# A change to a kernel

A Trainium2 kernel in raw Bass. Each change is traced through the code before it is run; then its result is given, and at the end why.

## The inputs

The reference program's inputs, by name, type and shape:

~~~text
L0_attn_x: float32 [16, 256, 128]
L0_attn_w_qkv: float32 [384, 128]
L0_attn_b_qkv: float32 [384]
L0_attn_w_o: float32 [128, 128]
L0_attn_b_o: float32 [128]
L0_ffn_Wqkv: float32 [384, 128]
L0_ffn_bqkv: float32 [384]
L0_ffn_Wo: float32 [128, 128]
L0_ffn_bo: float32 [128]
L0_ffn_g1: float32 [128]
L0_ffn_be1: float32 [128]
L0_ffn_g2: float32 [128]
L0_ffn_be2: float32 [128]
L0_ffn_Wg: float32 [8, 128]
L0_ffn_W1: float32 [8, 128, 512]
L0_ffn_b1: float32 [8, 512]
L0_ffn_W2: float32 [8, 512, 128]
L0_ffn_b2: float32 [8, 128]
~~~

## The kernel

This version passes the check below. Parts that the changes do not touch are left out, as marked.

~~~python
from contextlib import ExitStack
import concourse.bass as bass
from concourse import mybir
F32 = mybir.dt.float32
BF16 = mybir.dt.bfloat16
I32 = mybir.dt.int32
ALU = mybir.AluOpType
ACT = mybir.ActivationFunctionType
AX = mybir.AxisListType
P = 128
B1, L1 = 16, 256
H1, C1 = 16, 8
SCALE1 = 1.0 / float(P) ** 0.5
EPS = 1e-5
NT = B1 * L1 // P
HALF = 8
SLOTS = 4
EARLY = 8
LAST = B1 - 1
PRING = 8
def count(value):
    return max(value, 0) if isinstance(value, int) else value
def first_layer(nc, x, w_qkv, b_qkv, w_o, b_o, ident, identh, minus_half, xs, out, kept, loads2, loaded2, w, loads,
                loaded):
    with ExitStack() as ctx:
        def sb(name, shape, dt=F32):
            return ctx.enter_context(nc.sbuf_tensor(name, shape, dt))
        def pb(name, shape, dt=F32):
            return ctx.enter_context(nc.psum_tensor(name, shape, dt))
        def sem(name):
            return ctx.enter_context(nc.semaphore(name))
# ... lines 32 to 73 left out
        S = {n: sem(n) for n in names}
        x_t = x.rearrange("b (p c) d -> p b c d", p=P)
        pieces = ((0, 1), (1, 2), (2, 4), (4, B1))
        def fits(i, d):
            return 0 <= i + d <= LAST
        def piece(b):
            return next(k for k, (lo, hi) in enumerate(pieces) if lo <= b < hi)
        turns = {}
        def turn(*name):
            turns[name] = (len(turns) % 2, len(turns) // 2)
# ... lines 84 to 95 left out
        def place(h):
            return (0, 32 * (h % 4), h // 4) if h < 12 else (1, 32 * (h % 4), 0)
        def keys(b, h, rows, cols):
            tile, at, i = place(h)
            m = b % SLOTS
            return km[at:at + rows, m, i, cols] if tile == 0 else kraw[at:at + rows, m, 1, cols]
        def bank_of(b, h):
            if b < LAST:
                return psB[:, (16 * b + h) % 3, :]
            return psB[:, h % 5, :] if h % 5 < 3 else psA[:, h % 5 - 3, :]
        def queries(b, h, rows, cols):
            tile, at, _ = place(h)
            return q[at:at + rows, b % SLOTS, tile, cols]
        block = ctx.enter_context(nc.Block())
        @block.tensor
        def _(pe):
            T = nc.tensor
            def begin(*name):
                bank, before = turns[name]
                pe.wait_ge(S[f"free{bank}"], before)
                return bank
# ... lines 117 to 131 left out
            def prep_x(b):
                bank = begin("xT", b)
                pe.wait_ge(S["xn_ok"], b + 1)
                for c in range(2):
                    last = T.transpose(misc[bank][:, c * P:(c + 1) * P], xn[:, b % 2, c, :], ident[:, :])
                last.then_inc(S[f"full{bank}"], 1)
            def prep_qk(b, k, t):
                if t == 0:
                    made, n = turns[("xT", b)]
                    pe.wait_ge(S[f"free{made}"], n + 1)
                    begin("qk"[k], b)
                bank, _ = turns[("qk"[k], b)]
                made = T.matmul(misc[bank][:, t * L1:(t + 1) * L1], wqk[:, k, t, :], xnT[:, b % 2, :], start=True,
                                stop=True)
                if t == 1:
                    made.then_inc(S[f"full{bank}"], 1)
            def token_major(lhs, k, bank):
                for c in range(2):
                    last = T.matmul(misc[bank][:, c * P:(c + 1) * P], lhs[:, c * P:(c + 1) * P], wvo[:, k, :],
                                    start=True, stop=True)
                last.then_inc(S[f"full{bank}"], 1)
            def prep_v(b):
                bank = begin("v", b)
                token_major(xnT[:, b % 2, :], 0, bank)
# ... lines 156 to 183 left out
            def attend(b, quad):
                pe.wait_ge(S["b_free"], 16 * b + 4 * quad + 4)
                if quad == 0:
                    pe.wait_ge(S["v_ok"], b + 1)
                if quad % 2 == 0:
                    pe.wait_ge(S["o_ev"], 2 * b + quad // 2)
                for c in range(2):
                    for j in range(4):
                        last = T.matmul(psO[32 * j:32 * j + 32, (quad % 2) * L1:(quad % 2 + 1) * L1],
                                        v32[:, b % SLOTS, c, 4 * quad + j, :], pr[:, (4 * quad + j) % PRING, c, :],
                                        start=(c == 0), stop=(c == 1))
                last.then_inc(S["av_done"], 1)
            def max_rows(b, hf):
                bank = begin("max", b, hf)
                pe.wait_ge(S["a_free"], 16 * b + 8 * hf + 8)
                for c in range(2):
                    last = T.transpose(misc[bank][0:HALF, c * P:(c + 1) * P],
                                       nmax[:, b % 2, c, hf * HALF:(hf + 1) * HALF], ident[:, :])
                last.then_inc(S[f"full{bank}"], 1)
            def heads_to_tokens(b, hf):
                bank = begin("tokens", b, hf)
                pe.wait_ge(S["o_ev"], 2 * b + hf + 1)
                for c in range(2):
                    for k in range(2):
                        last = T.transpose(misc[bank][:, (2 * c + k) * P:(2 * c + k + 1) * P],
                                           osb[:, hf, k * L1 + c * P:k * L1 + (c + 1) * P], ident[:, :])
                last.then_inc(S[f"full{bank}"], 1)
            def heads_T(b):
                for hf in range(2):
                    made, n = turns[("tokens", b, hf)]
                    pe.wait_ge(S[f"free{made}"], n + 1)
                bank = begin("heads", b)
                for c in range(2):
                    last = T.transpose(misc[bank][:, c * P:(c + 1) * P], on[:, c, :], ident[:, :])
                last.then_inc(S[f"full{bank}"], 1)
            def project(b):
                made, n = turns[("heads", b)]
                pe.wait_ge(S[f"free{made}"], n + 1)
                bank = begin("out", b)
                token_major(onT, 1, bank)
# ... lines 224 to 281 left out
        def _(dve):
            V = nc.vector
            def ln_stats(kind, b, src, dst):
                for c in range(2):
                    V.bn_stats(st[kind][:, c, :], src[:, c, :]).then_inc(S[f"stats{kind}"], 1)
                for c in range(2):
                    dve.wait_ge(S[f"stats{kind}"], 2 * b + c + 1)
                    last = V.bn_aggr(dst[:, c, :], st[kind][:, c, :])
                last.then_inc(S[f"aggr{kind}"], 1)
            def stats_x(b):
                dve.wait_ge(S[f"ld_x{piece(b)}"], 16)
                dve.wait_ge(S["aggr0"], b)
                ln_stats(0, b, x_all[:, 2 * b:2 * b + 2, :], mv_x[:, 2 * b:2 * b + 2, :])
            def keys_in(b):
                bank, before = turns[("k", b)]
                dve.wait_ge(S[f"full{bank}"], before + 1)
                dve.wait_ge(S["b_full"], count(16 * (b - SLOTS + 1)))
                dve.wait_ge(S["km_ok"], count(b - SLOTS + 1))
                V.tensor_tensor(kraw[:, b % SLOTS, :, :], misc[bank][:, :].rearrange("p (t l) -> p t l", t=2),
                                b_cols[:, 2:4].unsqueeze(2).broadcast_to([P, 2, L1]), ALU.add
                                ).then_inc(S[f"free{bank}"], 1)
                dve.wait_ge(S[f"free{bank}"], before + 1)
                dve.sem_inc(S["k_ok"])
            def residual(b):
                bank, before = turns[("out", b)]
                dve.wait_ge(S[f"full{bank}"], before + 1)
                dve.wait_ge(S["xnb_ok"], b + 1)
                dve.wait_ge(S["x1_ok"], b)
                V.tensor_tensor(out=r1[:, :, :], in0=misc[bank][:, 0:2 * P].rearrange("p (c d) -> p c d", c=2),
                                in1=xnb_all[:, 2 * b:2 * b + 2, :], op=ALU.add).then_inc(S[f"free{bank}"], 1)
            def residual_stats(b):
                bank, before = turns[("out", b)]
                dve.wait_ge(S[f"free{bank}"], before + 1)
                ln_stats(1, b, r1, mv_r)
            def maxima(b, n):
                h = n ^ 2
                dve.wait_ge(S["a_full"], 16 * b + n + 1)
                if n % 8 == 0 and b >= 2:
                    bank, before = turns[("max", b - 2, n // 8)]
                    dve.wait_ge(S[f"full{bank}"], before + 1)
                V.tensor_reduce(nmax[:, b % 2, :, h], psA[:, n % 2, :].rearrange("p (c m) -> p c m", c=2),
                                AX.X, ALU.max, negate=True).then_inc(S["a_free"], 1)
# ... lines 324 to 392 left out
        def _(act):
            A = nc.scalar
            def ready(*name):
                bank, before = turns[name]
                act.wait_ge(S[f"full{bank}"], before + 1)
                return bank
            def turned_x(b):
                if b >= 2:
                    made, n = turns[("v", b - 2)]
                    act.wait_ge(S[f"full{made}"], n + 1)
                bank = ready("xT", b)
                A.activation(xnT[:, b % 2, :], misc[bank][:, 0:L1], ACT.Copy).then_inc(S[f"free{bank}"], 1)
            def queries_in(b):
                bank = ready("q", b)
                act.wait_ge(S["b_full"], count(16 * (b - SLOTS + 1)))
                for t in range(2):
                    last = A.activation(q[:, b % SLOTS, t, :], misc[bank][:, t * L1:(t + 1) * L1], ACT.Identity,
                                        bias=b_cols[:, t:t + 1])
                    last.then_inc(S["q_ok"], 1)
                act.wait_ge(S["q_ok"], 2 * b + 2)
                act.sem_inc(S[f"free{bank}"])
            def values_in(b):
                bank = ready("v", b)
                act.wait_ge(S["av_done"], count(4 * (b - SLOTS + 1)))
                A.activation(v32[:, b % SLOTS, :, :, 0:C1],
                             misc[bank][:, 0:2 * P].rearrange("p (a h c) -> p a h c", a=2, c=C1),
                             ACT.Copy).then_inc(S[f"free{bank}"], 1)
                _, before = turns[("v", b)]
                act.wait_ge(S[f"free{bank}"], before + 1)
                act.sem_inc(S["v_ok"])
            def max_rows(b, hf):
                act.wait_ge(S[f"mrow{hf}"], 32 * b)
                bank = ready("max", b, hf)
                A.activation(mT[:, hf, :], misc[bank][0:HALF, 0:L1], ACT.Copy).then_inc(S[f"free{bank}"], 1)
            def out_rows(b, hf):
                act.wait_ge(S["av_done"], 4 * b + 2 * hf + 2)
                if b >= 1:
                    ready("tokens", b - 1, hf)
                A.activation(osb[:, hf, :], psO[:, :], ACT.Copy).then_inc(S["o_ev"], 1)
            def exponentials(b, h):
                act.wait_ge(S["b_full"], 16 * b + h + 1)
                if h % 4 == 0:
                    act.wait_ge(S["av_done"], count(4 * b + h // 4 - 1))
                A.activation(pr[:, h % PRING, :, :].rearrange("p c l -> p (c l)"), bank_of(b, h), ACT.Exp,
                             scale=SCALE1).then_inc(S["b_free"], 1)
# ... lines 438 to 483 left out
        def _(pool):
            G = nc.gpsimd
# ... lines 486 to 498 left out
            def ln_scale(kind, b, mv):
                step = f"ln{kind}_step"
                pool.wait_ge(S[f"aggr{kind}"], b + 1)
                G.tensor_scalar(ve[kind][:, :], mv[:, :, 1], EPS, None, ALU.add).then_inc(S[step], 1)
                G.tensor_scalar(nm[kind][:, :], mv[:, :, 0], -1.0, None, ALU.mult).then_inc(S[step], 1)
                pool.wait_ge(S[step], (3 + kind) * b + 1)
                G.tensor_tensor(rs[kind][:, :], ve[kind][:, :], minus_half[:, :], ALU.pow).then_inc(S[step], 1)
                pool.wait_ge(S[step], (3 + kind) * b + 3)
            def norm_x(b):
                pool.wait_ge(S["xn_ok"], b)
                ln_scale(0, b, mv_x[:, 2 * b:2 * b + 2, :])
                if b >= 2:
                    bank, before = turns[("xT", b - 2)]
                    pool.wait_ge(S[f"full{bank}"], before + 1)
                for c in range(2):
                    last = G.tensor_scalar(xn[:, b % 2, c, :], x_all[:, 2 * b + c, :], nm[0][:, c:c + 1],
                                           rs[0][:, c:c + 1], ALU.add, ALU.mult)
                last.then_inc(S["xn_ok"], 1)
            def add_bo(b):
                pool.wait_ge(S["xn_ok"], b + 1)
                G.tensor_tensor(xnb_all[:, 2 * b:2 * b + 2, :], xn[:, b % 2, :, :],
                                bo_row[:, :].unsqueeze(1).broadcast_to([P, 2, P]), ALU.add).then_inc(S["xnb_ok"], 1)
            def spread(b):
                pool.wait_ge(S["k_ok"], b + 1)
                pool.wait_ge(S["b_full"], count(16 * (b - SLOTS + 1)))
                G.tensor_tensor(km[:, b % SLOTS, :, :],
                                kraw[:, b % SLOTS, 0, :].unsqueeze(1).broadcast_to([P, 3, L1]),
                                rows_of[:, :].unsqueeze(2).broadcast_to([P, 3, L1]), ALU.mult).then_inc(S["km_ok"], 1)
            def add_attention(b):
                ln_scale(1, b, mv_r)
                for c in range(2):
                    last = G.tensor_scalar(nr[:, c, :], r1[:, c, :], nm[1][:, c:c + 1], rs[1][:, c:c + 1],
                                           ALU.add, ALU.mult)
                last.then_inc(S["ln1_step"], 1)
                pool.wait_ge(S["ln1_step"], 4 * b + 4)
                G.tensor_tensor(x_all[:, 2 * b:2 * b + 2, :], nr[:, :, :], x_all[:, 2 * b:2 * b + 2, :],
                                ALU.add).then_inc(S["x1_ok"], 1)
            def iteration(i):
                if fits(i, 3):
                    norm_x(i + 3)
                    add_bo(i + 3)
                if fits(i, -2):
                    add_attention(i - 2)
                if fits(i, 2):
                    spread(i + 2)
            b1_of = w["b1T"][:, :].rearrange("p (e f) -> p e f", f=NF)
            def bias_part(f):
                to = w["part"] if f else w["bias"]
                pool.wait_ge(loaded, 16 * len(loads))
                pool.wait_ge(S["bias_ok"], f)
                G.tensor_tensor(to[:, :].rearrange("p (e d) -> p e d", d=P),
                                w["w2"][:, f, :].rearrange("p (e d) -> p e d", d=P),
                                b1_of[:, :, f:f + 1].broadcast_to([P, NE, P]), ALU.mult
                                ).then_inc(S["part_ok" if f else "bias_ok"], 1)
            def bias_sum(f):
                pool.wait_ge(S["part_ok"], f)
                pool.wait_ge(S["bias_ok"], f)
                G.tensor_tensor(w["bias"][:, :], w["bias"][:, :], w["part"][:, :], ALU.add).then_inc(S["bias_ok"], 1)
            def bias_rest():
                pool.wait_ge(S["bias_ok"], NF)
                G.tensor_tensor(w["bias"][0:1, :], w["bias"][0:1, :], w["b2r"][:, :], ALU.add)
                G.tensor_scalar(w["nb1T"][:, :], w["b1T"][:, :], -1.0, None, ALU.mult)
                G.memset(w["ones"][:, :], 1.0)
# ... lines 562 to 584 left out
            def load_x(k):
                lo, hi = pieces[k]
                sp.dma_start(x_all[:, 2 * lo:2 * hi, :].rearrange("p (b c) d -> p b c d", c=2),
                             x_t[:, lo:hi, :, :]).then_inc(S[f"ld_x{k}"], 16)
            def max_rows(b, hf):
                bank, before = turns[("max", b, hf)]
                sp.wait_ge(S[f"free{bank}"], before + 1)
                for k in range(2):
                    tile, row = ((0, 24), (0, 25), (0, 26), (1, 24))[2 * hf + k]
                    sp.dma_start(q[row:P:32, b % SLOTS, tile, :],
                                 mT[4 * k:4 * k + 4, hf, :]).then_inc(S[f"mrow{hf}"], 16)
            def x1_over(b):
                sp.wait_ge(S["x1_ok"], b + 1)
                sp.dma_start(xs[(L1 // 32) * b:(L1 // 32) * (b + 1), :, :].rearrange("p j d -> p (j d)"),
                             x_all[:, 2 * b:2 * b + 2, :].rearrange("p c d -> p (c d)")).then_inc(S["stored"], 16)
            def x1_out(b):
                sp.dma_start(out[b * L1:(b + 1) * L1, :].rearrange("(p c) d -> p c d", p=P),
                             x_all[:, 2 * b:2 * b + 2, :]).then_inc(kept, 16)
            def iteration(i):
                if fits(i, 0):
                    max_rows(i, 1)
                if fits(i, -3):
                    x1_over(i - 3)
                    x1_out(i - 3)
                if fits(i, 1):
                    max_rows(i + 1, 0)
# ... lines 611 to 635 left out
NSTEP = NT // 2
NE, DF = 8, 512
NS = (B1 * L1 + NE * (P - 1)) // P
REGION = NT * P + P
LAST_ROW = NE * REGION + (NS - NT) * P
YROW = P + 16
NPAD = NE + NS - NT
CHUNK = 8
CHUNKS = ((0, 8), (8, 8), (16, 8), (24, 4), (28, 4))
SORT_AT = {12: 0, 16: 1, 20: 2, 22: 3}
SEND_AT = {13: (0, 0, 2), 14: (0, 2, 2), 15: (0, 4, 2), 16: (0, 6, 2), 17: (1, 0, 2), 18: (1, 2, 2), 19: (1, 4, 2),
           20: (1, 6, 2), 21: (2, 0, 2), 22: (2, 2, 6), 23: (3, 0, 4)}
def attention_parameters(nc, ctx, w):
    Wqkv, bqkv, Wo, bo, g1, be1, Wg = w
    u_nat = ctx.enter_context(nc.sbuf_tensor("u_nat", [P, 4, P], F32))
    wg_nat = ctx.enter_context(nc.sbuf_tensor("wg_nat", [NE, P], F32))
    u_col = ctx.enter_context(nc.sbuf_tensor("u_col", [P, 3], F32))
    rows = ctx.enter_context(nc.sbuf_tensor("rows", [P, 3, P], F32))
    loads = [(u_nat[:, 0:3, :], Wqkv.rearrange("(k p) d -> p k d", p=P)), (u_nat[:, 3, :], Wo), (wg_nat[:, :], Wg)]
    loads += [(u_col[:, k:k + 1], bqkv[k * P:(k + 1) * P].rearrange("(p o) -> p o", o=1)) for k in range(3)]
    loads += [(rows[:, k, :], row.partition_broadcast(P)) for k, row in enumerate((bo, g1, be1))]
    return (u_nat, wg_nat, u_col, rows), loads
def second_attention(nc, parameters, loaded2, loads2, ident, identh, minus_half, xs, y_all, logits, w, loaded, loads,
                     y_sorted, slots, slot_i, base, sorting, sent, zeros, pad_i, padded):
    u_nat, wg_nat, u_col, rows = parameters
    with ExitStack() as ctx:
        def sb(name, shape, dt=F32):
            return ctx.enter_context(nc.sbuf_tensor(name, shape, dt))
        def pb(name):
            return ctx.enter_context(nc.psum_tensor(name, [P, 512], F32))
        uT = sb("uT", [P, 4, P])
        wgT = sb("wgT", [P, NE])
        before = sb("before", [P, P])
# ... lines 669 to 711 left out
        SUMS = L1 + 2 * NE
# ... lines 713 to 722 left out
        S = {n: ctx.enter_context(nc.semaphore("l2_" + n)) for n in names}
        def has(t, lag):
            return not isinstance(t, int) or 0 <= t - lag < NSTEP
        def pipeline(iteration):
            def run():
                for t in range(NSTEP + 8):
                    iteration(t, t % 4)
            return run
        def late(t):
            return t >= NSTEP
        block = ctx.enter_context(nc.Block())
        @block.tensor
        def _(pe):
            T = nc.tensor
# ... lines 737 to 742 left out
            def sums(k):
                n = CHUNKS[k][1] * NE
                pe.wait_ge(S["consts"], 2)
                pe.wait_ge(S["mine_ok"], k + 1)
                pe.wait_ge(S["sums_read"], k)
                flat = mine[:, 0:CHUNKS[k][1], :].rearrange("p j e -> p (j e)")
                T.matmul(psAL[:, SUMS:SUMS + n], before[:, :], flat, start=True, stop=True)
                T.matmul(psAL[:, SUMS + n:SUMS + 2 * n], every[:, :], flat, start=True,
                         stop=True).then_inc(S["sums_full"], 1)
# ... lines 752 to 833 left out
        def _(dve):
            V = nc.vector
            dve.wait_ge(loaded2, 16 * len(loads2))
            def make_mask():
                V.tensor_reduce(same[:, :], ident[:, :].rearrange("p (s r) -> p r s", r=8), AX.X,
                                ALU.add).then_inc(S["same_ok"], 1)
                dve.wait_ge(S["same_ok"], 1)
                V.tensor_scalar(mask[:, :].rearrange("p (s r) -> p s r", r=8),
                                same[:, :].unsqueeze(1).broadcast_to([P, S2, 8]), -1.0, 1e30, ALU.add,
                                ALU.mult).then_inc(S["mask_ok"], 1)
            def norm_x(i, n):
                dve.wait_ge(S["xn2_ok"], count(i))
                for c in range(2):
                    V.bn_stats(st_x[:, c, :], xs_flat[:, bass.ds(i * L1 + c * P, P)]).then_inc(S["xst"], 1)
                for c in range(2):
                    dve.wait_ge(S["xst"], count(2 * i + c + 1))
                    dve.sem_inc(S["passed"])
                    last = V.bn_aggr(mv_x[:, c, :], st_x[:, c, :])
                last.then_inc(S["xagg"], 1)
            def apply_x(i, n):
                dve.wait_ge(S["xrs_ok"], count(i + 1))
                dve.wait_ge(S["xnb2_ok"], count(i - 1))
                dve.wait_ge(S["xy_full"], count(i - 1))
                for c in range(2):
                    last = V.tensor_scalar(x2n[:, n, c, :], xs_flat[:, bass.ds(i * L1 + c * P, P)],
                                           nm_x[:, c:c + 1], rs_x[:, c:c + 1], ALU.add, ALU.mult)
                last.then_inc(S["xn2_ok"], 1)
            def maxima(i, c):
                dve.wait_ge(S["s_full"], count(2 * i + c + 1))
                V.tensor_reduce(nmax2[:, c, :], psS[c][:, :].rearrange("p (h k) -> p h k", h=H2), AX.X,
                                ALU.max, negate=True).then_inc(S["m_step"], 1)
                dve.wait_ge(S["m_step"], count(2 * i + c + 1))
                dve.wait_ge(S["p_ok"], count(8 * (i - 1) + 4 * c + 4))
                V.tensor_scalar(nbias[:, c, :], nmax2[:, c, :], SCALE2, None,
                                ALU.mult).then_inc(S["max_ok"], 1)
            Z = CHUNK // 2
            sorts = [0]
            def sort_step(instruction):
                sorts[0] += 1
                instruction.then_inc(S["sorting"], 1)
                dve.wait_ge(S["sorting"], sorts[0])
# ... lines 875 to 909 left out
            def finish_y(i, n, t):
                dve.wait_ge(S["yln_step"], 3 * i + 2)
                V.tensor_tensor(yg[:, :, :], yn[:, :, :], rows[:, 1:2, :].broadcast_to([P, 2, P]),
                                ALU.mult).then_inc(S["yln_step"], 1)
                dve.wait_ge(S["yln_step"], 3 * i + 3)
                dve.wait_ge(S["xy_full"], t)
                dve.wait_ge(S["y_kept"], count(i - 1))
                V.tensor_tensor(yout[:, n, :, :], yg[:, :, :], rows[:, 2:3, :].broadcast_to([P, 2, P]),
                                ALU.add).then_inc(S["y_ok"], 1)
# ... lines 919 to 968 left out
                        last = V.bn_aggr(mv_y[:, n, c, :], st_y[:, c, :])
                    last.then_inc(S["yagg"], 1)
                if has(t, 8):
                    dve.wait_ge(S["al_full"], count(t - 3))
                    if has(t, 4):
                        dve.wait_ge(S["att_ok"], count(t - 3))
                    dve.sem_inc(S["passed"])
                    V.tensor_copy(logits[:, bass.ds((t - 8) * 2, 2), :],
                                  psAL[:, L1:L1 + 2 * NE].rearrange("p (c e) -> p c e", c=2)).then_inc(S["lg_ok"], 1)
                if t in SORT_AT:
                    find(SORT_AT[t])
            pipeline(iteration)()
            mark(len(CHUNKS) - 1)
            find(len(CHUNKS) - 1)
            V.tensor_copy(pad_i[:, :], base[:, :]).then_inc(S["pads_ok"], 1)
            steps = [0]
            def step(instruction):
                steps[0] += 1
                instruction.then_inc(S["tail"], 1)
                dve.wait_ge(S["tail"], steps[0])
            Y = NE // 2
            V.memset(ends[0][:, 0:Y], 0.0)
            V.memset(ends[1][:, 0:Y], 0.0)
            dve.wait_ge(S["start_ok"], 1)
            V.tensor_scalar(full[:, :], number[:, 0:NT], float(P), None, ALU.mult)
            step(V.tensor_tensor(total[:, :], base[:, :], start[:, :], ALU.subtract))
            step(V.tensor_tensor(more[:, :, :], total[:, :].unsqueeze(2).broadcast_to([P, NE, NT]),
                                 full[:, :].unsqueeze(1).broadcast_to([P, NE, NT]), ALU.is_gt))
            step(V.tensor_reduce(ends[0][:, Y:], more[:, :, :], AX.X, ALU.add))
            V.tensor_scalar(hop[:, :], ends[0][:, Y:], -float(P), float(REGION), ALU.mult, ALU.add)
            for k in range(3):
                a, b = ends[k % 2], ends[1 - k % 2]
                step(V.tensor_tensor(b[:, Y:], a[:, Y:], a[:, Y - 2 ** k:Y + NE - 2 ** k], ALU.add))
            end = ends[1]
            step(V.tensor_tensor(past[:, :, :], end[:, Y:].unsqueeze(1).broadcast_to([P, NS, NE]),
                                 number[:, 0:NS].unsqueeze(2).broadcast_to([P, NS, NE]), ALU.is_le))
            step(V.tensor_tensor(hops[:, :, :], past[:, :, :], hop[:, :].unsqueeze(1).broadcast_to([P, NS, NE]),
                                 ALU.mult))
            step(V.tensor_reduce(row[:, :], hops[:, :, :], AX.X, ALU.add))
            step(V.scalar_tensor_tensor(out=row[:, :], in0=number[:, 0:NS], scalar=float(P), in1=row[:, :],
                                        op0=ALU.mult, op1=ALU.add))
            V.tensor_copy(row_i[:, :], row[:, :]).then_inc(S["rows_ok"], 1)
            step(V.tensor_reduce(owner[:, :], past[:, :, :], AX.X, ALU.add))
            step(V.tensor_scalar(owner[:, :], owner[:, :], float(NE - 1), None, ALU.min))
            V.tensor_scalar(w1_i[:, :], owner[:, :], float(DF), None, ALU.mult).then_inc(S["owner_ok"], 1)
            V.tensor_scalar(w2_i[:, :], owner[:, :], float(P), None, ALU.mult).then_inc(S["owner_ok"], 1)
            V.tensor_scalar(b1_i[:, :], owner[:, :], float(DF // P), None, ALU.mult).then_inc(S["owner_ok"], 1)
        @block.scalar
        def _(act):
            A = nc.scalar
            act.wait_ge(loaded2, 16 * len(loads2))
            act.wait_ge(S["wT_full"], 1)
            A.activation(uT[:, :, :].rearrange("p k d -> p (k d)"), psS[0][:, :], ACT.Copy).then_inc(S["wT_ok"], 1)
            A.activation(wgT[:, :], psS[1][:, 0:NE], ACT.Copy).then_inc(S["wT_ok"], 1)
            def exponentials(i, n, c):
                act.wait_ge(S["max_ok"], count(2 * i + c + 1))
                act.wait_ge(S["pt_full"], count(2 * (i - 2) + c + 1))
                for h in range(H2):
                    A.activation(prob[:, n, c, h, :], psS[c][:, h * P:(h + 1) * P], ACT.Exp,
                                 bias=nbias[:, c, h:h + 1], scale=SCALE2,
                                 accum_out=den[:, n, c, h:h + 1]).then_inc(S["p_ok"], 1)
            def iteration(t, m):
                if has(t, 1):
                    act.wait_ge(S["q_zero"], 1)
                    act.wait_ge(S["qk_full"], count(t))
                    act.wait_ge(S["s_full"], count(2 * (t - 1) - 2))
                    act.wait_ge(S["k_ok"], count(t))
                    for h in range(H2):
                        mine = slice(C2 * h, C2 * h + C2)
                        last = A.activation(qT2[mine, (m - 1) % 2, h, :], psQK[mine, 0:L1], ACT.Identity,
                                            bias=u_col[mine, 0:1])
                    last.then_inc(S["q_ok"], 1)
                if has(t, 4):
                    i = t - 4
                    for c in range(2):
                        act.wait_ge(S["pt_full"], count(2 * i + c + 1))
                        act.wait_ge(S["al_full"], count(i))
                        A.activation(probT[:, c, :], psP[c][:, :], ACT.Copy).then_inc(S["pt_ok"], 1)
                if has(t, 0) or has(t, 7):
                    act.wait_ge(S["xy_full"], count(t + 1))
                    act.wait_ge(S["vo_full"], count(min(t - 1, NSTEP) if isinstance(t, int) else t - 1))
                    act.wait_ge(S["al_full"], count(t - 4))
                    lo, hi = (0 if has(t, 0) else L1), (2 * L1 if has(t, 7) else L1)
                    A.activation(xy[:, m % 2, lo:hi], psXY[:, lo:hi], ACT.Copy).then_inc(S["xy_read"], 1)
                if has(t, 1):
                    act.wait_ge(S["vo_full"], count(t))
                    act.wait_ge(S["al_full"], count(t - 4))
                    A.activation(v2[:, (m - 1) % 4, :, :].rearrange("p c d -> p (c d)"), psVO[:, 0:L1],
                                 ACT.Copy).then_inc(S["v2_ok"], 1)
                if has(t, 2):
                    exponentials(t - 2, m % 2, 0)
                if has(t, 4):
                    act.wait_ge(S["al_full"], count(t - 3))
                    act.wait_ge(S["vo_full"], count(t))
                    A.activation(attT[:, :], psAL[:, 0:L1], ACT.Identity, bias=u_col[:, 2:3]
                                 ).then_inc(S["att_ok"], 1)
                if has(t, 2):
                    exponentials(t - 2, m % 2, 1)
            pipeline(iteration)()
            act.wait_ge(S["zeros_ok"], 1)
            act.wait_ge(S["pads_ok"], 1)
            for e in range(0, NE, 2):
                r = act.value_load(pad_i[0:1, e:e + 1], min_val=0, max_val=LAST_ROW - P)
                act.dma_start(y_sorted[bass.ds(r, P), :], zeros[:, e, :]).then_inc(padded, 16)
        @block.gpsimd
        def _(pool):
            G = nc.gpsimd
            pool.wait_ge(loaded2, 16 * len(loads2))
            def blank_rows():
                G.memset(zeros[:, :, :], 0.0).then_inc(S["ids_ok"], 1)
                pool.wait_ge(S["ids_ok"], 1)
                G.iota(zeros[:, :, P:P + 1].bitcast(I32), [[1, NPAD]], base=B1 * L1, channel_multiplier=NPAD
                       ).then_inc(S["zeros_ok"], 1)
            def token_numbers():
                G.memset(y_all[:, :, P:], 0.0).then_inc(S["ids_ok"], 1)
                pool.wait_ge(S["ids_ok"], 2)
                G.iota(y_all[:, :, P:P + 1].bitcast(I32), [[1, NT]], base=0, channel_multiplier=NT
                       ).then_inc(S["ids_ok"], 1)
                pool.wait_ge(S["ids_ok"], 3)
            def sort_constants():
                for e in range(NE):
                    G.memset(pref[:, e:e + 1], float(NE - e))
                    G.memset(base[:, e:e + 1], float(e * REGION))
                for k in range(2):
                    G.memset(run[k][:, 0:CHUNK // 2, :], 0.0)
                G.memset(every[:, :], 1.0).then_inc(S["consts"], 1)
                pool.wait_ge(S["consts"], 1)
                G.affine_select(out=before[:, :], in_=every[:, :], compare_op=ALU.is_gt, fill=0.0, base=0,
                                pattern=[[1, P]], channel_multiplier=-1).then_inc(S["consts"], 1)
            def scale_of(agg, step, i, mv, ve, nm, rs):
                pool.wait_ge(S[agg], count(i + 1))
                pool.sem_inc(S["passed"])
                G.tensor_scalar(ve[:, :], mv[:, :, 1], EPS, None, ALU.add).then_inc(S[step], 1)
                G.tensor_scalar(nm[:, :], mv[:, :, 0], -1.0, None, ALU.mult).then_inc(S[step], 1)
                pool.wait_ge(S[step], count(2 * i + 2))
                return G.tensor_tensor(rs[:, :], ve[:, :], minus_half[:, :], ALU.pow)
            def ready_x(i, n):
                scale_of("xagg", "xstep", i, mv_x, ve_x, nm_x, rs_x).then_inc(S["xrs_ok"], 1)
            def add_bo(i, n):
                pool.wait_ge(S["xn2_ok"], count(i + 1))
                G.tensor_tensor(y_all[:, bass.ds(i * 2, 2), 0:P], x2n[:, n, :, :],
                                rows[:, 0:1, :].broadcast_to([P, 2, P]), ALU.add).then_inc(S["xnb2_ok"], 1)
            def send(k, first, n):
                lo, size = CHUNKS[k]
                pool.wait_ge(S["slots_ok"], k + 1)
                pool.wait_ge(S["y_kept"], (lo + size) // 2)
                for j in range(lo + first, lo + first + n):
                    G.indirect_dma_start(y_sorted, bass.IndirectOffsetOnAxis(slot_i[:, j:j + 1], 0), y_all[:, j, :],
                                         None).then_inc(sent, 16)
            def finish_y(i, n, t):
                pool.wait_ge(S["yln_step"], 3 * i + 2)
                G.tensor_tensor(yg[:, :, :], yn[:, :, :], rows[:, 1:2, :].broadcast_to([P, 2, P]),
                                ALU.mult).then_inc(S["yln_step"], 1)
                pool.wait_ge(S["yln_step"], 3 * i + 3)
                pool.wait_ge(S["xy_full"], t)
                pool.wait_ge(S["y_kept"], count(i - 1))
                G.tensor_tensor(yout[:, n, :, :], yg[:, :, :], rows[:, 2:3, :].broadcast_to([P, 2, P]),
                                ALU.add).then_inc(S["y_ok"], 1)
            def iteration(t, m):
                if has(t, 0):
                    ready_x(t, m % 2)
                if isinstance(t, int) and t == 0:
                    G.memset(qT2[:, :, :, :], 0.0).then_inc(S["q_zero"], 1)
                if has(t, 0):
                    add_bo(t, m % 2)
                if isinstance(t, int) and 1 <= t <= 3:
                    (blank_rows, token_numbers, sort_constants)[t - 1]()
                if isinstance(t, int) and t == 17:
                    for k in range(40):
                        G.memset(number[:, k:k + 1], float(k))
                    for e in range(NE):
                        last = G.memset(start[:, e:e + 1], float(e * REGION))
                    last.then_inc(S["start_ok"], 1)
                if has(t, 6):
                    i, n = t - 6, m % 2
                    if late(t):
                        pool.wait_ge(S["yln_step"], 3 * i)
                    scale_of("yagg", "ystep", i, mv_y[:, n, :, :], ve_y, nm_y, rs_y).then_inc(S["yln_step"], 1)
                    pool.wait_ge(S["yln_step"], 3 * i + 1)
                    pool.sem_inc(S["passed"])
                    for c in range(2):
                        last = G.tensor_scalar(yn[:, c, :], r2[:, n, c, :], nm_y[:, c:c + 1], rs_y[:, c:c + 1],
                                               ALU.add, ALU.mult)
                    last.then_inc(S["yln_step"], 1)
                    if not late(t):
                        finish_y(i, n, t)
                if t in SEND_AT:
                    send(*SEND_AT[t])
            pipeline(iteration)()
            send(len(CHUNKS) - 1, 0, CHUNKS[-1][1])
        @block.sync
        def _(sp):
            sp.wait_ge(S["zeros_ok"], 1)
            sp.dma_start(y_sorted[NE * REGION:LAST_ROW, :].rearrange("(p n) d -> p (n d)", p=P),
                         zeros[:, NE:, :].rearrange("p n d -> p (n d)")).then_inc(padded, 16)
            sp.wait_ge(S["pads_ok"], 1)
            for e in range(1, NE, 2):
                r = sp.value_load(pad_i[0:1, e:e + 1], min_val=0, max_val=LAST_ROW - P)
                sp.dma_start(y_sorted[bass.ds(r, P), :], zeros[:, e, :]).then_inc(padded, 16)
NF = DF // P
RING = 24
WRING = 8
SIZES = [4] * 8 + [3, 2, 2]
FIRST = [sum(SIZES[:g]) for g in range(len(SIZES))]
GROUPS = len(SIZES)
def expert_weights(nc, ctx, w):
    W1, b1, W2, b2, g2, be2 = w
    t = {"w1": [P, NE * DF], "w2": [P, NF, NE * P], "b2r": [1, NE * P], "g2r": [P, P], "be2r": [P, P],
         "nb1T": [P, NE * NF], "b1T": [P, NE * NF], "bias": [P, NE * P], "part": [P, NE * P], "ones": [P, P]}
    t = {name: ctx.enter_context(nc.sbuf_tensor("e_" + name, shape, F32)) for name, shape in t.items()}
    loads = [(t["w1"][:, :].rearrange("p (e f) -> p e f", f=DF), W1.rearrange("e d f -> d e f"))]
    loads += [(t["w2"][:, f, :].rearrange("p (e d) -> p e d", d=P),
               W2[:, f * P:(f + 1) * P, :].rearrange("e p d -> p e d")) for f in range(NF)]
    loads += [(t["b1T"][:, :], b1.rearrange("e (f p) -> p (e f)", p=P)),
              (t["b2r"][:, :], b2.rearrange("(o e) d -> o (e d)", o=1)),
              (t["g2r"][:, :], g2.partition_broadcast(P)), (t["be2r"][:, :], be2.partition_broadcast(P))]
    return t, loads
def experts(nc, w, ident, kept, sorting, sent, padded, y_sorted, out):
    with ExitStack() as ctx:
        def sb(name, shape, dt=F32):
            return ctx.enter_context(nc.sbuf_tensor(name, shape, dt))
        def pb(name):
            return [ctx.enter_context(nc.psum_tensor(f"{name}{k}", [P, 512], F32)) for k in range(2)]
        ys = sb("ys", [P, RING, YROW])
        ids = ys[:, :, :].bitcast(I32)
        yT = sb("yT", [P, 3, P])
        own = sb("own", [P, 3, DF])
        hT = sb("hT", [P, 2, NF, P])
        z0 = sb("z0", [P, 2, 4, P])
        z1 = sb("z1", [P, 2, 4, P])
        z2 = sb("z2", [P, 2, 4, P])
        wz = sb("wz", [P, WRING, P])
        st = [sb(f"st_z{k}", [P, 4, 6]) for k in range(2)]
        mv = [sb(f"mv_z{k}", [P, 4, 2]) for k in range(2)]
        sd = [sb(f"sd_z{k}", [P, 4]) for k in range(2)]
        rs = [sb(f"rs_z{k}", [P, 2, 4]) for k in range(2)]
        nb = [sb(f"nb_z{k}", [P, 2, 4]) for k in range(2)]
        eps = sb("eps", [P, 1])
        psT, psH, psO = pb("psT"), pb("psH"), pb("psO")
        names = ["consts", "t_full", "yT_ok", "own_ok", "h_full", "h_ok", "o_full", "z0_ok", "st0", "st1", "mv0",
                 "mv1", "sd0", "sd1", "inv0", "inv1", "rs0", "rs1", "z1_ok", "z2_step", "z2_ok", "w_ok"]
        names += [f"ys{r}" for r in range(RING)] + [f"put{r}" for r in range(WRING)]
        S = {n: ctx.enter_context(nc.semaphore("ex_" + n)) for n in names}
        w1_i, w2_i, b1_i, row_i = sorting
        def ends(g):
            return FIRST[g] + SIZES[g]
        def group(t):
            return next(g for g in range(GROUPS) if t < ends(g))
        def at(t, lag):
            for g in range(GROUPS):
                if t == ends(g) - 1 + lag:
                    return g
            return None
        STEPS = NS + 11
        block = ctx.enter_context(nc.Block())
        @block.tensor
        def _(pe):
            T = nc.tensor
            def turn(t):
                pe.wait_ge(S[f"ys{t % RING}"], 16 * (t // RING + 1))
                if t >= 2:
                    pe.wait_ge(S["yT_ok"], t - 1)
                T.transpose(psT[t % 2][:, 0:P], ys[:, t % RING, 0:P], ident[:, :]).then_inc(S["t_full"], 1)
            def hidden(t):
                pe.wait_ge(S["yT_ok"], t + 1)
                pe.wait_ge(S["own_ok"], t + 1)
                if t >= 2:
                    pe.wait_ge(S["h_ok"], t - 1)
                for f in range(NF):
                    last = T.matmul(psH[t % 2][:, f * P:(f + 1) * P], own[:, t % 3, f * P:(f + 1) * P],
                                    yT[:, t % 3, :], start=True, stop=True)
                last.then_inc(S["h_full"], 1)
            def output(t):
                g = group(t)
                k = t - FIRST[g]
                e = pe.value_load(w2_i[0:1, t:t + 1], min_val=0, max_val=(NE - 1) * P)
                pe.wait_ge(S["h_ok"], t + 1)
                if k == 0 and g >= 2:
                    pe.wait_ge(S["z0_ok"], g - 1)
                to = psO[g % 2][:, k * P:(k + 1) * P]
                T.matmul(to, w["ones"][:, :], w["bias"][:, bass.ds(e, P)], start=True, stop=False)
                for f in range(NF):
                    last = T.matmul(to, hT[:, t % 2, f, :], w["w2"][:, f, bass.ds(e, P)], start=False,
                                    stop=(f == NF - 1))
                last.then_inc(S["o_full"], 1)
            turn(0)
            turn(1)
            for t in range(NS + 1):
                if t < NS:
                    hidden(t)
                if t + 2 < NS:
                    turn(t + 2)
                if t >= 1:
                    output(t - 1)
        @block.vector
        def _(dve):
            V = nc.vector
            def relu(t):
                e = dve.value_load(b1_i[0:1, t:t + 1], min_val=0, max_val=(NE - 1) * NF)
                dve.wait_ge(S["h_full"], t + 1)
                if t >= 2:
                    dve.wait_ge(S["o_full"], t - 1)
                V.tensor_tensor(hT[:, t % 2, :, :], psH[t % 2][:, :].rearrange("p (f n) -> p f n", f=NF),
                                w["nb1T"][:, bass.ds(e, NF)].unsqueeze(2).broadcast_to([P, NF, P]),
                                ALU.max).then_inc(S["h_ok"], 1)
            def summed(g):
                n = SIZES[g]
                dve.wait_ge(S["o_full"], ends(g))
                if g >= 2:
                    dve.wait_ge(S["z1_ok"], ends(g - 2))
                V.tensor_tensor(z0[:, g % 2, 0:n, :], psO[g % 2][:, 0:n * P].rearrange("p (k d) -> p k d", d=P),
                                ys[:, FIRST[g] % RING:FIRST[g] % RING + n, 0:P], ALU.add).then_inc(S["z0_ok"], 1)
            def statistics(kind, g, ks, src):
                if ks[0] == 0:
                    dve.wait_ge(S["z0_ok" if kind == 0 else "z2_ok"], g + 1)
                    dve.wait_ge(S[f"mv{kind}"], g)
                for k in ks:
                    V.bn_stats(st[kind][:, k, :], src[:, k, :]).then_inc(S[f"st{kind}"], 1)
            def moments(kind, g):
                dve.wait_ge(S[f"st{kind}"], ends(g))
                dve.wait_ge(S[f"rs{kind}"], g)
                for k in range(SIZES[g]):
                    last = V.bn_aggr(mv[kind][:, k, :], st[kind][:, k, :])
                last.then_inc(S[f"mv{kind}"], 1)
            def scales(kind, g):
                n, s = SIZES[g], g % 2
                dve.wait_ge(S[f"sd{kind}"], g + 1)
                if g >= 2:
                    dve.wait_ge(S["w_ok" if kind else "z1_ok"], ends(g - 2))
                V.reciprocal(rs[kind][:, s, 0:n], sd[kind][:, 0:n]).then_inc(S[f"inv{kind}"], 1)
                dve.wait_ge(S[f"inv{kind}"], g + 1)
                V.scalar_tensor_tensor(out=nb[kind][:, s, 0:n], in0=mv[kind][:, 0:n, 0], scalar=-1.0,
                                       in1=rs[kind][:, s, 0:n], op0=ALU.mult, op1=ALU.mult
                                       ).then_inc(S[f"rs{kind}"], 1)
            def affine(g):
                n = SIZES[g]
                dve.wait_ge(S["z1_ok"], ends(g))
                if g >= 2:
                    dve.wait_ge(S["w_ok"], ends(g - 2))
                V.tensor_tensor(z2[:, g % 2, 0:n, :], z1[:, g % 2, 0:n, :],
                                w["g2r"][:, :].unsqueeze(1).broadcast_to([P, n, P]), ALU.mult
                                ).then_inc(S["z2_step"], 1)
                dve.wait_ge(S["z2_step"], g + 1)
                V.tensor_tensor(z2[:, g % 2, 0:n, :], z2[:, g % 2, 0:n, :],
                                w["be2r"][:, :].unsqueeze(1).broadcast_to([P, n, P]), ALU.add
                                ).then_inc(S["z2_ok"], 1)
            for t in range(STEPS):
                if t < NS:
                    relu(t)
                if (g := at(t, 4)) is not None:
                    scales(0, g)
                if (g := at(t, 9)) is not None:
                    scales(1, g)
                if (g := at(t, 2)) is not None:
                    summed(g)
                    statistics(0, g, range(0, min(2, SIZES[g])), z0[:, g % 2, :, :])
                if (g := at(t, 3)) is not None:
                    if SIZES[g] > 2:
                        statistics(0, g, range(2, SIZES[g]), z0[:, g % 2, :, :])
                    moments(0, g)
                if (g := at(t, 5)) is not None:
                    affine(g)
                if (g := at(t, 7)) is not None:
                    statistics(1, g, range(0, min(2, SIZES[g])), z2[:, g % 2, :, :])
                if (g := at(t, 8)) is not None:
                    if SIZES[g] > 2:
                        statistics(1, g, range(2, SIZES[g]), z2[:, g % 2, :, :])
                    moments(1, g)
        @block.scalar
        def _(act):
            A = nc.scalar
            def fetch(t):
                e = act.value_load(w1_i[0:1, t:t + 1], min_val=0, max_val=(NE - 1) * DF)
                if t >= 3:
                    act.wait_ge(S["h_full"], t - 2)
                A.activation(own[:, t % 3, :], w["w1"][:, bass.ds(e, DF)], ACT.Copy).then_inc(S["own_ok"], 1)
            def turned(t):
                act.wait_ge(S["t_full"], t + 1)
                if t >= 3:
                    act.wait_ge(S["h_full"], t - 2)
                A.activation(yT[:, t % 3, :], psT[t % 2][:, 0:P], ACT.Copy).then_inc(S["yT_ok"], 1)
            def deviation(kind, g):
                n = SIZES[g]
                act.wait_ge(S["consts"], 1)
                act.wait_ge(S[f"mv{kind}"], g + 1)
                act.wait_ge(S[f"inv{kind}"], g)
                A.activation(sd[kind][:, 0:n], mv[kind][:, 0:n, 1], ACT.Sqrt, bias=eps[:, :]
                             ).then_inc(S[f"sd{kind}"], 1)
            def apply(kind, g, k, to, src):
                return A.activation(to, src, ACT.Identity, bias=nb[kind][:, g % 2, k:k + 1],
                                    scale=rs[kind][:, g % 2, k:k + 1])
            def first_norm(g):
                act.wait_ge(S["rs0"], g + 1)
                if g >= 2:
                    act.wait_ge(S["z2_step"], g - 1)
                for k in range(SIZES[g]):
                    apply(0, g, k, z1[:, g % 2, k, :], z0[:, g % 2, k, :]).then_inc(S["z1_ok"], 1)
            def second_norm(g, ks):
                for k in ks:
                    n = FIRST[g] + k
                    act.wait_ge(S["rs1"], g + 1)
                    if n >= WRING:
                        act.wait_ge(S[f"put{n % WRING}"], 16 * (n // WRING))
                    apply(1, g, k, wz[:, n % WRING, :], z2[:, g % 2, k, :]).then_inc(S["w_ok"], 1)
# ... lines 1373 to 1376 left out
            for t in range(STEPS):
# ... lines 1378 to 1382 left out
                if (g := at(t, 9)) is not None:
                    second_norm(g, range(0, min(2, SIZES[g])))
                if (g := at(t, 10)) is not None:
                    second_norm(g, range(2, SIZES[g]))
                if (g := at(t, 3)) is not None:
                    deviation(0, g)
# ... lines 1389 to 1391 left out
        def _(pool):
            G = nc.gpsimd
            G.memset(eps[:, :], EPS).then_inc(S["consts"], 1)
            def put(t):
                pool.wait_ge(S["w_ok"], t + 1)
                G.indirect_dma_start(out, bass.IndirectOffsetOnAxis(ids[:, t % RING, P:P + 1], 0),
                                     wz[:, t % WRING, :], None, compute_op=ALU.add
                                     ).then_inc(S[f"put{t % WRING}"], 16)
            pool.wait_ge(kept, 16 * B1)
            for t in range(NS):
                put(t)
        @block.sync
        def _(sp):
            sp.wait_ge(sent, 16 * NT)
            sp.wait_ge(padded, 16 * (NE + 1))
            for t in range(NS):
                r = sp.value_load(row_i[0:1, t:t + 1], min_val=0, max_val=LAST_ROW - P)
                if t >= RING:
                    before = t - RING
                    sp.wait_ge(S[f"put{before % WRING}"], 16 * (before // WRING + 1))
                sp.dma_start(ys[:, t % RING, :], y_sorted[bass.ds(r, P), :]).then_inc(S[f"ys{t % RING}"], 16)
            for r in range(WRING):
                sp.wait_ge(S[f"put{r}"], 16 * len(range(r, NS, WRING)))
def build_program(nc, a, out):
    with ExitStack() as ctx:
        ident = ctx.enter_context(nc.sbuf_tensor("ident", [P, P], F32))
        identh = ctx.enter_context(nc.sbuf_tensor("identh", [P, P], BF16))
        minus_half = ctx.enter_context(nc.sbuf_tensor("minus_half", [P, 2], F32))
        xs = ctx.enter_context(nc.sbuf_tensor("xs", [P, NT, P], F32))
        y_sorted = nc.dram_tensor("y_sorted", (LAST_ROW, YROW), F32).ap()
        kept = ctx.enter_context(nc.semaphore("kept"))
        loaded2 = ctx.enter_context(nc.semaphore("loaded2"))
        parameters, loads2 = attention_parameters(nc, ctx, [a[k] for k in ("Wqkv", "bqkv", "Wo", "bo", "g1", "be1",
                                                                           "Wg")])
        loaded = ctx.enter_context(nc.semaphore("loaded"))
# ... lines 1427 to 1429 left out
        y_all = ctx.enter_context(nc.sbuf_tensor("y_all", [P, NT, YROW], F32))
        logits = ctx.enter_context(nc.sbuf_tensor("logits", [P, NT, NE], F32))
        slots = ctx.enter_context(nc.sbuf_tensor("slots", [P, NT], F32))
        slot_i = ctx.enter_context(nc.sbuf_tensor("slot_i", [P, NT], I32))
        base = ctx.enter_context(nc.sbuf_tensor("base", [P, NE], F32))
        sorting = [ctx.enter_context(nc.sbuf_tensor(name, [P, n], I32))
                   for name, n in (("w1_i", NS), ("w2_i", NS), ("b1_i", NS), ("row_i", NS))]
        sent = ctx.enter_context(nc.semaphore("sent"))
        padded = ctx.enter_context(nc.semaphore("padded"))
        zeros = ctx.enter_context(nc.sbuf_tensor("zeros", [P, NPAD, YROW], F32))
        pad_i = ctx.enter_context(nc.sbuf_tensor("pad_i", [P, NE], I32))
# ... lines 1441 to 1444 left out
def kernel(L0_attn_x, L0_attn_w_qkv, L0_attn_b_qkv, L0_attn_w_o, L0_attn_b_o, L0_ffn_Wqkv, L0_ffn_bqkv, L0_ffn_Wo,
# ... lines 1446 to 1456 left out
    for name, array in given.items():
        arrays[name] = np.ascontiguousarray(array)
        args[name] = nc.dram_tensor(name, arrays[name].shape, mybir.dt.from_np(arrays[name].dtype),
                                    kind="ExternalInput").ap()
    out = nc.dram_tensor("out", (B1 * L1 + NPAD * P, P), F32, kind="ExternalOutput").ap()
# ... lines 1462 to 1465 left out
~~~

## The check

Each version is built for the chip and then run in the instruction-level simulator with its race detector on. The run must end, and the outputs must be finite and agree with the reference within bounds. A version can fail by a data race, a semaphore race, a deadlock, NaN or inf, wrong values, a read of memory that it has not written, or a refusal by the build. The simulator fills memory that was never written with NaN and refuses most reads of bytes that still belong to an earlier tile.

## Change 1, to the kernel above

~~~diff
--- before.py
+++ after.py
@@ -1166,9 +1166,9 @@
                 r = sp.value_load(pad_i[0:1, e:e + 1], min_val=0, max_val=LAST_ROW - P)
                 sp.dma_start(y_sorted[bass.ds(r, P), :], zeros[:, e, :]).then_inc(padded, 16)
 NF = DF // P
-RING = 24
+RING = 23
 WRING = 8
-SIZES = [4] * 8 + [3, 2, 2]
+SIZES = [1, 2] + [4] * 8 + [3, 1]
 FIRST = [sum(SIZES[:g]) for g in range(len(SIZES))]
 GROUPS = len(SIZES)
 def expert_weights(nc, ctx, w):
~~~

### Trace

1. The diff, hunk by hunk.
   - `RING = 24` becomes 23. It touches the shape of `ys` and its view `ids`, the semaphores `ys{r}`, every `t % RING`, and the reload wait on `put`.
   - `SIZES` becomes `[1, 2] + [4] * 8 + [3, 1]`. It touches `FIRST`, `GROUPS` (now 12), `ends`, `at`, `psO[g % 2]`, the z buffers, and every group count in `experts`.

2. Totals. NS = (4096 + 8·127) // 128 = 5112 // 128 = 39. The new sizes add to 1 + 2 + 32 + 3 + 1 = 39, so all tiles are covered. `FIRST` = 0, 1, 3, 7, 11, 15, 19, 23, 27, 31, 35, 38. The values of `ends(g) - 1` are 0, 2, 6, 10, 14, 18, 22, 26, 30, 34, 37, 38. STEPS = 50, and the largest lag gives 38 + 10 = 48, inside the loop. `ys` shrinks, so space is no question.

3. Does a group wrap around the ring in `ys[:, FIRST[g] % RING:FIRST[g] % RING + n, 0:P]`? Group 6 starts at 19 and takes slots 19 to 22, the last one of 23. Group 7 starts at 23, slot 0. Groups 8, 9, 10 and 11 start at slots 4, 8, 12 and 15. None crosses slot 22, so the slices are in bounds and name the right tiles.

4. Is a slot of `ys` reloaded too early? Load 23 waits for `put0` at 16·(0 // 8 + 1) = 16, the completion of put 0. That put follows `w_ok`, which follows `z0` of group 0, hence the read by `summed(0)`. Load 38 waits for put 15 on `put7` at 32. The same chain covers the transpose and the `ids` read of the DMA itself. Can this starve the loads? Put b needs vector and scalar steps up to about b + 13, and PE transposes two ahead need load b + 15, less than b + 23. The ring of 23 holds.

5. PSUM at the short first groups. `output(3)` has k = 0, g = 2 and waits `z0_ok` ≥ 1, which `summed(0)` gives at vector step 2. `output(7)` waits for 2, given at step 4. `output(38)` has g = 11 and waits for 10, from `summed(9)` at step 36. `to` stays within 4·128 = 512 fp32, one bank. No bank is reused before its reader is done.

6. Vector statistics at the start. Step 2 runs `summed(0)` and `statistics(0, 0, [0])`, with waits `z0_ok` ≥ 1 and `mv0` ≥ 0. Step 3 runs `moments(0, 0)`, making `mv0` 1. Step 4 runs `scales(0, 0)`, then `summed(1)` and `statistics(0, 1, [0, 1])`, which needs `mv0` ≥ 1 and has it. Step 5 runs `moments(0, 1)`, waiting `st0` ≥ 3 and `rs0` ≥ 1; both are met. The gap of 2 steps between groups 0 and 1 is enough.

7. A middle trip: group 5 (end 18) has its statistics at steps 20 and 21 and moments at 21. Group 6 begins at 24 and waits `mv0` ≥ 6, already reached by groups 0 to 5.

8. The tail has a gap of one step: ends 37 and 38. Does group 11 start before group 10 has its moments? Group 9 (34) has `moments(0, 9)` at step 37, so `mv0` = 10. Step 39 is lag 2 of group 10: `summed(10)`, then statistics 0 and 1, waiting `mv0` ≥ 10, met. At step 40, `at(40, 2)` gives 11 and `at(40, 3)` gives 10. The lag 2 branch stands first in the loop body.

9. In that branch `statistics(0, 11, range(0, 1))` has `ks[0] == 0`, so it executes `dve.wait_ge(S[f"mv{kind}"], g)`, that is `mv0` ≥ 11. The only printed increment of `mv0` is `last.then_inc(S[f"mv{kind}"], 1)` in `moments`. The eleventh is `moments(0, 10)`, in the lag 3 branch of step 40, later in the same vector instruction stream. The engine stands at its own wait with `mv0` = 10 and never reaches the instruction that would raise it.

10. Could the old list have met this? Its last ends were 31, 34, 36 and 38, with at least two steps between neighbours, so each moments came a step before the next start. The new list alone makes lag 2 of one group coincide with lag 3 of the previous one.

11. Remaining places. Kind 1 has the same shape at step 45: `statistics(1, 11, …)` would need `mv1` ≥ 11 before `moments(1, 10)`. Some lines of the scalar loop are left out; they cannot help, since the blocked wait depends on a vector instruction behind it. Downstream, `sd0` for group 10 never comes, so the final puts are never made and sync waits too.

12. Weighing: the ring change closes, the early groups close, and the tail self-wait on `mv0` is met on every schedule. No earlier race or bad value was found. The forecast is a deadlock on the vector queue at step 40.

Verdict before the run: it deadlocks (chance of passing: 2 in 100).

### Result

The version deadlocked.

~~~text
DeadlockException: Deadlock detected!
simulate(): machine quiescent with 7 timeline(s) still parked — deadlock:
  Core 0: DVE waits for an instruction of its own.
  Core 0: DVE is stuck at I-12326 (BNStats, kernel.py:1286): ex_mv0 (Sem210) is 10 and must be >= 11. DVE I-12332 (BNStatsAggregate, kernel.py:1291) would add 1, but comes 5 instructions after this wait, on the same engine; 1 more instruction would add to it.
  Core 0: SP is stuck at I-14093 (EventSemaphore, just after kernel.py:1412): ex_put0 (Sem245) is 64 and must be >= 80. PL I-13498 (DMACopy, kernel.py:1397) would add 16, but comes 3 instructions after I-13493, where PL is stuck.
  Core 0: PL is stuck at I-13493 (RegisterMove, just before kernel.py:1397): ex_w_ok (Sem221) is 31 and must be >= 32. ACT I-13333 (Activation, kernel.py:1358) would add 1, but comes 13 instructions after I-13313, where ACT is stuck; 7 more instructions would add to it.
  Core 0: ACT is stuck at I-13313 (EventSemaphore, just before kernel.py:1355): ex_mv0 (Sem210) is 10 and must be >= 11. DVE I-12332 (BNStatsAggregate, kernel.py:1291) would add 1, but comes 5 instructions after I-12326, where DVE is stuck; 1 more instruction would add to it.
  Core 0: PE is stuck at I-14105 (EventSemaphore, just after kernel.py:1251): barrier_Pool_Activation_PE_DVE_SP_release (Sem97) is 0 and must be >= 1. PL I-14112 (EventSemaphore) would add 4, but comes 19 instructions after I-13493, where PL is stuck.
~~~

## Trying a fix

Steps 8 and 9 found it: DVE at line 1286 holds `ex_mv0` at 10, needs 11, and its own line 1291 comes 5 instructions later. The tail `[3, 1]` set it off. Neighbouring group ends must lie two steps apart, which also covers `ex_mv1` in step 11.

~~~diff
--- before.py
+++ after.py
@@ -1169,5 +1169,5 @@
 RING = 23
 WRING = 8
-SIZES = [1, 2] + [4] * 8 + [3, 1]
+SIZES = [1, 2] + [4] * 8 + [2, 2]
 FIRST = [sum(SIZES[:g]) for g in range(len(SIZES))]
 GROUPS = len(SIZES)
~~~

The sum stays 39 in 12 groups, and the last ends become 34, 36 and 38, as in the passing kernel. So `moments(0, 10)` runs at step 39 and `statistics(0, 11, ...)` at step 40; kind 1 follows at 44 and 45. The last groups take slots 12 to 15 of the 23, without a wrap. The left-out scalar lines and the ring of 23 remain the risk; it is small. Chance of passing: 93 in 100.

The patched version passed the check.

The run confirms that the patched version, not run on a chip, ends without the self-wait; `RING = 23` was not tested alone. The patch cures the fault and gives up only the tail `[3, 1]`. The cause's "must lie two steps apart" is too strong: wider gaps serve too, and the lag 3 and lag 8 branches placed before lags 2 and 7 would also put each increment before its wait, though no run tested that.

## Why change 1 failed

An engine cannot pass a wait whose only remaining increments stand behind it in its own stream. The rule comes from the code: `moments` must be issued before the next group's `statistics`. The old list protected these lines because its neighbouring ends lay at least two tiles apart. The Trainium skill's page on TensorE calls the VectorE queue strict FIFO, so a chip would hang as well (not run).

The trace in hindsight. The forecast of a deadlock was right, by the real cause. Steps 8 and 9 decided it.

Step 10 is false in "each moments came a step before the next start": in the old list only the gaps of two give one step. For tile ends 31 and 34 the moments run at step 34 and the next start is at 36, two steps. Step 8 is false in "The lag 2 branch stands first in the loop body": `relu` and the lag 4 and lag 9 branches come before it, and what matters is only that it comes before the lag 3 branch.

The kind 1 blockage in step 11 was never reached; the patched version has `moments(1, 10)` at step 44, before the start at 45. It also keeps `RING = 23` and the short first groups, so its pass supports steps 3 to 7 in the simulator, except what they say of where group 11 starts: it now begins at tile 37, slot 14. Step 11 set the left-out scalar lines aside with a sound reason.

To carry over. When group sizes change in a lagged software pipeline, compute the steps at which neighbouring groups fall due, especially around a group of size 1. Where two stages meet in one step, check that the body issues the increment before the same engine's wait for it.
